# A change to a kernel

A Trainium2 kernel in raw Bass. Each change is traced through the code before it is run; then its result is given, and at the end why.

## The inputs

From the reference program:

~~~python
kernel_name = 'mk_xattn_ffn_d1_seqx_r8_78fb73'
~~~

The reference program's inputs, by name, type and shape:

~~~text
x: float32 [4, 256, 256]
itok_BxS_13_99985: int32 [4, 256]
ctx_2048: float32 [4, 256, 256]
L0_ffn_gate_w: float32 [1024, 256]
L0_ffn_gate_b: float32 [1024]
L0_ffn_val_w: float32 [1024, 256]
L0_ffn_val_b: float32 [1024]
L0_ffn_out_w: float32 [256, 1024]
L0_ffn_out_b: float32 [256]
~~~

## The kernel

This version passes the check below. Parts that the changes do not touch are left out, as marked.

~~~python
from contextlib import ExitStack
import numpy as np
import concourse.bass as bass
from concourse import mybir
ALU = mybir.AluOpType
ACT = mybir.ActivationFunctionType
AXIS_X = mybir.AxisListType.X
F32 = mybir.dt.float32
F32R = mybir.dt.float32r
BF16 = mybir.dt.bfloat16
I32 = mybir.dt.int32
P = 128
TOKENS, D = 1024, 256
E, F = 4, 256
HIDDEN = 4 * D
VOCAB = 12500
PER_EXPERT = VOCAB // E
TILES = TOKENS // P
GROUPS = 2
GT = TILES // GROUPS
GN = GT * P
KD = D // P
KH = HIDDEN // P
FB = F // P
UNITS = GROUPS * E * FB
GU = E * FB
QCOLS = D + P
CH = HIDDEN // 512
EPS = 1e-5
CLIP = 1e-5
QMAX = 127.0
ROUND = 12582912.0
def unit(n):
    return n // GU, n % GU // FB, n % FB
def build(nc, x, ids, ctx_t, gate_t, val_t, out_t, gate_b, val_b, out_b, eye, out):
    with ExitStack() as stack:
        def sb(name, shape, dt):
            return stack.enter_context(nc.sbuf_tensor(name, shape, dt))
        def sem(name):
            return stack.enter_context(nc.semaphore(name))
        x_sb = sb("x_sb", [P, TILES, D], F32)
        ids_sb = sb("ids_sb", [P, TOKENS], I32)
        ident = sb("ident", [P, P], F32)
        ident_bf = sb("ident_bf", [P, P], BF16)
        ones = sb("ones", [P, P], F32)
        ctx_sb = sb("ctx_sb", [P, E, KD, F], F32)
        ctx_hi = sb("ctx_hi", [P, E, KD, F], F32R)
        ctx_lo = sb("ctx_lo", [P, E, KD, F], F32R)
        ge = sb("ge", [P, E - 1, TOKENS], BF16)
        mask = sb("mask", [P, E - 1, TOKENS], BF16)
        minus_half = sb("minus_half", [P, GT], F32)
        stats = sb("stats", [P, TILES, 6], F32)
# ... lines 53 to 58 stand in the diff
        silu = sb("silu", [P, 2, GN], F32)
        silu_masked = sb("silu_masked", [P, 2, GN], F32)
        gu = sb("gu", [P, 2, GN], F32)
# ... lines 62 to 69 stand in the diff
        inv_gamma = sb("inv_gamma", [P, 3], F32)
        above = sb("above", [P, 2048], BF16)
        w_q = sb("w_q", [P, 3, 2048], BF16)
        bias_sb = sb("bias_sb", [P, 2, KH], F32)
        bias_n = sb("bias_n", [P, 2, KH], F32)
        bias_r = sb("bias_r", [P, 2, KH], F32)
        bias_r2 = sb("bias_r2", [P, 2, KH], F32)
        bias_part = sb("bias_part", [P, 3, 2, KH], BF16)
        bias_rows = sb("bias_rows", [P, 2 * HIDDEN], BF16)
        out_b_sb = sb("out_b_sb", [P, D], F32)
        x1 = sb("x1", [P, TILES, D], F32)
        x1b = sb("x1b", [P, TILES, D], F32)
        stats2 = sb("stats2", [P, TILES, 6], F32)
        mean_var2 = sb("mean_var2", [P, TILES, 2], F32)
        var_eps2 = sb("var_eps2", [P, TILES], F32)
        rstd2 = sb("rstd2", [P, TILES], F32)
        h2 = h
        h2_max = sb("h2_max", [P, TILES], F32)
        step_x = sb("step_x", [P, TILES], F32)
        scale_x = sb("scale_x", [P, TILES], F32)
        scale_r = sb("scale_r", [P, TILES], F32)
        scale_r2 = sb("scale_r2", [P, TILES], F32)
        deq = sb("deq", [P, TILES, 2], F32)
        q_ext = sb("q_ext", [P, TILES, QCOLS], BF16)
        qt = sb("qt", [P, TILES, KD + 1, P], BF16)
        gate_act = sb("gate_act", [P, 2, HIDDEN], F32)
        hid = sb("hid", [P, 2, HIDDEN], F32)
        hid_max = sb("hid_max", [P, TILES], F32)
        step_h = sb("step_h", [P, TILES], F32)
        scale_h = sb("scale_h", [P, TILES], F32)
        deq_out = sb("deq_out", [P, TILES], F32)
        hid_q = sb("hid_q", [P, 2, HIDDEN], BF16)
        hid_t = sb("hid_t", [P, 2, KH, P], BF16)
# ... lines 103 to 116 stand in the diff
        w_in = [sem(f"w_in{i}") for i in range(3)]
        bias_in = sem("bias_in")
        out_b_in = sem("out_b_in")
# ... lines 120 to 126 stand in the diff
        h_made = sem("h_made")
        ht_done = sem("ht_done")
        ht_hi_made = sem("ht_hi_made")
        ht_lo_made = sem("ht_lo_made")
        ctx_hi_made = sem("ctx_hi_made")
        ctx_lo_made = sem("ctx_lo_made")
# ... lines 133 to 135 left out
        gu_made = sem("gu_made")
# ... lines 137 to 139 left out
        abs_summed = sem("abs_summed")
        w_total = sem("w_total")
        gamma_chain = sem("gamma_chain")
        gamma_made = sem("gamma_made")
        above_made = sem("above_made")
        w_q_made = sem("w_q_made")
        bias_chain = sem("bias_chain")
        bias_parts = sem("bias_parts")
        bias_placed = sem("bias_placed")
        x1_made = sem("x1_made")
        x1b_made = sem("x1b_made")
        var2_ready = sem("var2_ready")
        rstd2_made = sem("rstd2_made")
        h2_made = sem("h2_made")
        scale_chain = sem("scale_chain")
        scale_x_made = sem("scale_x_made")
        deq_made = sem("deq_made")
        coef_made = sem("coef_made")
        h2_rounded = sem("h2_rounded")
        q_made = sem("q_made")
        qt_done = sem("qt_done")
        qt_made = sem("qt_made")
        gv_done = sem("gv_done")
        gate_made = sem("gate_made")
        hid_made = sem("hid_made")
        hid_chain = sem("hid_chain")
        scale_h_made = sem("scale_h_made")
        hid_rounded = sem("hid_rounded")
        hid_q_made = sem("hid_q_made")
        hidt_done = sem("hidt_done")
        hidt_made = sem("hidt_made")
        o_done = sem("o_done")
        result_made = sem("result_made")
        stored = sem("stored")
        x_v = x.rearrange("(p j) d -> p j d", p=P)
        out_v = out.rearrange("(p j) d -> p j d", p=P)
        def in_group(g):
            return slice(g * GT, (g + 1) * GT)
        def flat(ap):
            return ap.rearrange("p a b -> p (a b)")
# ... lines 180 to 199 stand in the diff
                        bias_rows[row:row + 1, i * HIDDEN:(i + 1) * HIDDEN],
                        bias_part[:, part, i, :],
                    ).then_inc(bias_placed, 16)
            for j in range(TILES):
                sp.wait_ge(result_made, j + 1)
                sp.dma_start(out_v[:, j, :], result[:, j, :]).then_inc(stored, 16)
            sp.wait_ge(stored, 16 * TILES)
        @block.gpsimd
# ... lines 208 to 247 stand in the diff
                tokens = slice(g * GN, (g + 1) * GN)
# ... lines 249 to 272 stand in the diff
            def split_ctx(e):
                act.wait_ge(ctx_in[e], 16)
                act.activation(ctx_hi[:, e, :, :], ctx_sb[:, e, :, :], ACT.Copy).then_inc(ctx_hi_made, 1)
# ... lines 276 to 298 stand in the diff
                if n < UNITS:
                    act.wait_ge(p_done, n + 1)
                    if n >= 2:
                        act.wait_ge(silu_masked_made, n - 1)
                    act.activation(silu[:, n % 2, :], p_ps[n % 2], ACT.Silu).then_inc(silu_made, 1)
                if n >= 1:
                    m = n - 1
                    act.wait_ge(gu_made, m + 1)
# ... lines 307 to 368 stand in the diff
                dve.tensor_tensor(ht_lo[:, k, tokens], ht_ps[k], ht_hi[:, k, tokens].bitcast(F32),
                                  ALU.subtract).then_inc(ht_lo_made, 1)
            def rest_ctx(e):
                dve.wait_ge(ctx_hi_made, e + 1)
                dve.tensor_tensor(flat(ctx_lo[:, e, :, :]), flat(ctx_sb[:, e, :, :]),
                                  flat(ctx_hi[:, e, :, :]).bitcast(F32), ALU.subtract).then_inc(ctx_lo_made, 1)
            def make_ge(i):
# ... lines 376 to 397 stand in the diff
                dve.wait_ge(bias_in, 32)
                for i in range(2):
                    dve.tensor_scalar(bias_n[:, i, :], bias_sb[:, i, :], inv_gamma[:, i:i + 1], -1.0,
                                      ALU.mult, ALU.mult).then_inc(bias_chain, 1)
                dve.wait_ge(bias_chain, 2)
                dve.tensor_copy(bias_part[:, 0, :, :], bias_n[:, :, :]).then_inc(bias_parts, 1)
                dve.wait_ge(bias_parts, 1)
                dve.tensor_tensor(bias_r[:, :, :], bias_n[:, :, :], bias_part[:, 0, :, :], ALU.subtract).then_inc(bias_chain, 1)
                dve.wait_ge(bias_chain, 3)
                dve.tensor_copy(bias_part[:, 1, :, :], bias_r[:, :, :]).then_inc(bias_parts, 1)
                dve.wait_ge(bias_parts, 2)
                dve.tensor_tensor(bias_r2[:, :, :], bias_r[:, :, :], bias_part[:, 1, :, :], ALU.subtract).then_inc(bias_chain, 1)
                dve.wait_ge(bias_chain, 4)
                dve.tensor_copy(bias_part[:, 2, :, :], bias_r2[:, :, :]).then_inc(bias_parts, 1)
            def add_y(g):
                dve.wait_ge(y_done, GU * (g + 1))
# ... lines 414 to 449 stand in the diff
                ins.then_inc(deq_made, 1)
            def gu_unit(n):
# ... lines 452 to 454 left out
                dve.tensor_tensor(gu[:, n % 2, :], silu_masked[:, n % 2, :], p_ps[n % 2], ALU.mult).then_inc(gu_made, 1)
            def lo_unit(n):
                dve.wait_ge(gu_hi_made, n + 1)
                if n >= 2:
# ... lines 459 to 524 stand in the diff
                for c in range(CH):
                    dve.wait_ge(gate_made, CH * j + c + 1)
                    if j >= 2:
                        dve.wait_ge(hid_q_made, j - 1)
# ... lines 529 to 534 stand in the diff
                dve.wait_ge(hid_chain, 2 * j + 1)
                dve.tensor_scalar(step_h[:, j:j + 1], hid_max[:, j:j + 1], CLIP, 1.0 / QMAX, ALU.max,
                                  ALU.mult).then_inc(hid_chain, 1)
# ... lines 538 to 554 stand in the diff
                        if k == 0:
                            pe.wait_ge(h_made, g * GT + j + 1)
                        last = pe.transpose(ht_ps[k][:, j * P:(j + 1) * P],
                                            h[:, g * GT + j, k * P:(k + 1) * P], ident[:, :])
                    last.then_inc(ht_done, 1)
            def product(n):
                g, e, fb = unit(n)
                tokens = slice(g * GN, (g + 1) * GN)
# ... lines 563 to 642 stand in the diff
                    last = pe.transpose(hidt_ps[j % 2][:, k, :], hid_q[:, j % 2, k * P:(k + 1) * P], ident_bf[:, :])
                last.then_inc(hidt_done, 1)
            def output(j):
                if j == 0:
                    pe.wait_ge(w_q_made, 12)
                    pe.wait_ge(qt_made, 2 * GROUPS)
                if j >= 2:
                    pe.wait_ge(result_made, j - 1)
                pe.wait_ge(hidt_made, j + 1)
                for k in range(KH):
# ... lines 653 to 663 stand in the diff
    import concourse.bacc as bacc
    from concourse.bass_utils import run_bass_kernel_spmd
# ... lines 666 to 669 left out
    arrays = {
        "x": lay(x.reshape(TOKENS, D)),
        "ids": lay(ids.reshape(P, TILES).T).reshape(TOKENS),
        "ctx_t": lay(ctx.transpose(0, 2, 1).reshape(E, KD, P, F).transpose(2, 0, 1, 3)),
        "gate_t": lay(gate.T.reshape(KD, P, HIDDEN).transpose(1, 0, 2)).reshape(P, KD * HIDDEN),
        "val_t": lay(val.T.reshape(KD, P, HIDDEN).transpose(1, 0, 2)).reshape(P, KD * HIDDEN),
        "out_t": lay(wo.T.reshape(KH, P, D).transpose(1, 0, 2)).reshape(P, KH * D),
# ... lines 677 to 688 left out
~~~

## The check

Each version is built for the chip and then run in the instruction-level simulator with its race detector on. The run must end, and the outputs must be finite and agree with the reference within bounds. A version can fail by a data race, a semaphore race, a deadlock, NaN or inf, wrong values, a read of memory that it has not written, or a refusal by the build. The simulator fills memory that was never written with NaN and refuses most reads of bytes that still belong to an earlier tile. The race detector takes semaphore waits and drains, with what follows from them, as order. Queue order serves between TensorE's matmuls and transposes, except in the row-tile case below; on another engine it does not order a compute instruction's write after an earlier compute instruction's read, whatever the distance. It also counts as data races, when nothing orders them, two engines on one PSUM bank and 32-partition quadrant, reads included; two matmuls from different row tiles of one tiling mode into one bank and quadrant; and two Pool instructions in which different Q7 cores both read or both write the same 16 partitions, the cores being counted from each operand's start partition. A wait on an engine's compute instruction covers its earlier compute instructions. Most reads of SBUF or PSUM bytes last written under another tensor's name are refused, padding included.

## Change 1, to the kernel above

~~~diff
--- before.py
+++ after.py
@@ -53,6 +53,8 @@
         mean_var = sb("mean_var", [P, TILES, 2], F32)
         var_eps = sb("var_eps", [P, TILES], F32)
         rstd = sb("rstd", [P, TILES], F32)
+        shift = sb("shift", [P, TILES], F32)
+        shift2 = sb("shift2", [P, TILES], F32)
         h = sb("h", [P, TILES, D], F32)
         ht_hi = sb("ht_hi", [P, KD, TOKENS], F32R)
         ht_lo = sb("ht_lo", [P, KD, TOKENS], F32R)
@@ -62,8 +64,8 @@
         gu_hi = sb("gu_hi", [P, 2, GN], F32R)
         gu_lo = sb("gu_lo", [P, 2, GN], F32R)
         w_sb = sb("w_sb", [P, 3, 2048], F32)
-        w_abs = sb("w_abs", [P, 2048], BF16)
-        w_sum = sb("w_sum", [P, 3], F32)
+        w_abs = sb("w_abs", [P, 1024], BF16)
+        w_sum = sb("w_sum", [P, 3, 2], F32)
         gamma = sb("gamma", [P, 3], F32)
         half = sb("half", [P, 3], F32)
         neg_half = sb("neg_half", [P, 3], F32)
@@ -103,14 +105,14 @@
         result = sb("result", [P, TILES, D], F32)
         bank = [stack.enter_context(nc.psum_tensor(f"bank{i}", [P, 512], F32)) for i in range(8)]
         y_ps = [bank[i][:, 0:D] for i in range(GT)]
-        gv_ps = [bank[i][:, :] for i in range(4)]
+        gv_ps = [bank[i][:, :] for i in (4, 5, 0, 1)]
         p_ps = [bank[4][:, :], bank[5][:, :]]
-        hidt_ps = [bank[4 + i][:, :].bitcast(BF16).rearrange("p (k t) -> p k t", k=KH) for i in range(2)]
+        hidt_ps = [bank[2 + i][:, :].bitcast(BF16).rearrange("p (k t) -> p k t", k=KH) for i in range(2)]
         ht_ps = [bank[6][:, :], bank[7][:, :]]
         qt_ps = [bank[6 + i][:, 0:QCOLS].bitcast(BF16).rearrange("p (j c) -> p j c", j=2) for i in range(2)]
         o_ps = [bank[6][:, 0:D], bank[7][:, 0:D]]
-        gamma_ps = bank[6][:, 508:511]
-        x_in = [sem(f"x_in{g}") for g in range(GROUPS)]
+        gamma_ps = [bank[7][:, i:i + 1] for i in range(3)]
+        x_in = [sem(f"x_in{i}") for i in range(3)]
         ids_in = sem("ids_in")
         eye_in = sem("eye_in")
         ctx_in = [sem(f"ctx_in{e}") for e in range(E)]
@@ -120,7 +122,11 @@
         consts = sem("consts")
         ident_made = sem("ident_made")
         ge_made = sem("ge_made")
+        mask0_made = sem("mask0_made")
         mask_made = sem("mask_made")
+        shift_made = sem("shift_made")
+        shift2_made = sem("shift2_made")
+        deq_out_made = sem("deq_out_made")
         ln_chain = sem("ln_chain")
         var_ready = sem("var_ready")
         rstd_made = sem("rstd_made")
@@ -180,20 +186,21 @@
         block = stack.enter_context(nc.Block())
         @block.sync
         def _(sp):
-            sp.dma_start(x_sb[:, in_group(0), :], x_v[:, in_group(0), :]).then_inc(x_in[0], 16)
+            sp.dma_start(x_sb[:, 0:2, :], x_v[:, 0:2, :]).then_inc(x_in[0], 16)
+            sp.dma_start(x_sb[:, 2:4, :], x_v[:, 2:4, :]).then_inc(x_in[1], 16)
             sp.dma_start(ident[:, :], eye).then_inc(eye_in, 16)
             sp.dma_start(ctx_sb[:, 0, :, :], ctx_t[:, 0, :, :]).then_inc(ctx_in[0], 16)
             sp.dma_start(ids_sb[:, :], ids.partition_broadcast(P)).then_inc(ids_in, 16)
             for e in range(1, E):
                 sp.dma_start(ctx_sb[:, e, :, :], ctx_t[:, e, :, :]).then_inc(ctx_in[e], 16)
-            sp.dma_start(x_sb[:, in_group(1), :], x_v[:, in_group(1), :]).then_inc(x_in[1], 16)
+            sp.dma_start(x_sb[:, in_group(1), :], x_v[:, in_group(1), :]).then_inc(x_in[2], 16)
             for i, w in enumerate((gate_t, val_t, out_t)):
                 sp.dma_start(w_sb[:, i, :], w).then_inc(w_in[i], 16)
             sp.dma_start(bias_sb[:, 0, :], gate_b).then_inc(bias_in, 16)
             sp.dma_start(bias_sb[:, 1, :], val_b).then_inc(bias_in, 16)
             sp.dma_start(out_b_sb[:, :], out_b.partition_broadcast(P)).then_inc(out_b_in, 16)
             sp.wait_ge(bias_parts, 3)
-            sp.wait_ge(consts, 4)
+            sp.wait_ge(consts, 3)
             for row, part in enumerate((0, 1, 2, 0, 1, 0)):
                 for i in range(2):
                     sp.dma_start(
@@ -208,40 +215,41 @@
         def _(pool):
             pool.memset(minus_half[:, :], -0.5).then_inc(consts, 1)
             pool.memset(ones[:, :], 1.0).then_inc(consts, 1)
-            pool.memset(q_ext[:, :, D:QCOLS], 0.0).then_inc(consts, 1)
             pool.memset(bias_rows[:, :], 0.0).then_inc(consts, 1)
-            def make_rstd(g):
-                pool.wait_ge(consts, 1)
-                pool.wait_ge(var_ready, g + 1)
-                pool.tensor_tensor(rstd[:, in_group(g)], var_eps[:, in_group(g)], minus_half[:, :],
-                                   ALU.pow).then_inc(rstd_made, 1)
-            def make_masks():
-                pool.wait_ge(ge_made, 1)
-                pool.tensor_scalar(mask[:, 0, :], ge[:, 0, :], -1.0, 1.0, ALU.mult, ALU.add).then_inc(mask_made, 1)
-            def make_mask(e):
-                pool.wait_ge(ge_made, e + 1)
-                pool.tensor_tensor(mask[:, e, :], ge[:, e - 1, :], ge[:, e, :], ALU.subtract).then_inc(mask_made, 1)
-            def make_rstd2(g):
-                pool.wait_ge(var2_ready, g + 1)
-                pool.tensor_tensor(rstd2[:, in_group(g)], var_eps2[:, in_group(g)], minus_half[:, :],
-                                   ALU.pow).then_inc(rstd2_made, 1)
+            def make_rstd(first, count, variance, result, ready, need, made):
+                pool.wait_ge(ready, need)
+                tiles = slice(first, first + count)
+                pool.tensor_tensor(result[:, tiles], variance[:, tiles], minus_half[:, 0:count],
+                                   ALU.pow).then_inc(made, 1)
             def make_x1b(g):
                 pool.wait_ge(out_b_in, 16)
-                pool.wait_ge(x1_made, GT * (g + 1))
                 for j in range(g * GT, (g + 1) * GT):
+                    pool.wait_ge(x1_made, j + 1)
                     pool.tensor_tensor(x1b[:, j, :], x1[:, j, :], out_b_sb[:, :], ALU.add).then_inc(x1b_made, 1)
-            def make_q(g):
-                pool.wait_ge(h2_rounded, GT * (g + 1))
-                pool.wait_ge(consts, 3)
-                pool.tensor_scalar(q_ext[:, in_group(g), 0:D], h2[:, in_group(g), :], -ROUND, 1.0,
+            def round_h2(j):
+                pool.wait_ge(scale_x_made, j // GT + 1)
+                pool.wait_ge(h2_made, j + 1)
+                pool.tensor_scalar(h2[:, j, :], h2[:, j, :], scale_x[:, j:j + 1], ROUND,
+                                   ALU.mult, ALU.add).then_inc(h2_rounded, 1)
+            def make_q(j):
+                pool.wait_ge(h2_rounded, j + 1)
+                pool.wait_ge(consts, 4)
+                pool.tensor_scalar(q_ext[:, j, 0:D], h2[:, j, :], -ROUND, 1.0,
                                    ALU.add, ALU.mult).then_inc(q_made, 1)
-            make_rstd(0)
-            make_masks()
+            pool.wait_ge(consts, 1)
+            make_rstd(0, 2, var_eps, rstd, var_ready, 1, rstd_made)
+            make_rstd(2, 2, var_eps, rstd, var_ready, 2, rstd_made)
+            pool.memset(q_ext[:, :, D:QCOLS], 0.0).then_inc(consts, 1)
+            pool.wait_ge(ge_made, 1)
+            pool.tensor_scalar(mask[:, 0, :], ge[:, 0, :], -1.0, 1.0, ALU.mult, ALU.add).then_inc(mask0_made, 1)
             for n in range(UNITS):
                 g, e, fb = unit(n)
                 pool.wait_ge(silu_made, n + 1)
-                pool.wait_ge(mask_made, min(e, 2) + 1)
-                if e == E - 1:
+                if e == 0:
+                    pool.wait_ge(mask0_made, 1)
+                elif e < E - 1:
+                    pool.wait_ge(mask_made, e)
+                else:
                     pool.wait_ge(ge_made, E - 1)
                 if n >= 2:
                     pool.wait_ge(gu_made, n - 1)
@@ -249,24 +257,32 @@
                 chosen = mask[:, e, tokens] if e < E - 1 else ge[:, E - 2, tokens]
                 pool.tensor_tensor(silu_masked[:, n % 2, :], silu[:, n % 2, :], chosen,
                                    ALU.mult).then_inc(silu_masked_made, 1)
-                if n in (0, 1):
-                    make_mask(n + 1)
                 if n == 2:
-                    make_rstd(1)
-                if n == 11:
-                    make_rstd2(0)
-                if n == 14:
-                    make_q(0)
-            make_rstd2(1)
-            make_q(1)
-            make_x1b(0)
-            make_x1b(1)
+                    make_rstd(GT, GT, var_eps, rstd, var_ready, 3, rstd_made)
+                if n == 10:
+                    make_rstd(0, GT, var_eps2, rstd2, var2_ready, 1, rstd2_made)
+                if n in (13, 14):
+                    for j in range(2 * (n - 13), 2 * (n - 12)):
+                        round_h2(j)
+                        make_q(j)
+            make_rstd(GT, GT, var_eps2, rstd2, var2_ready, 2, rstd2_made)
             for j in range(TILES):
+                pool.wait_ge(scale_h_made, j + 1)
+                pool.tensor_scalar(hid[:, j % 2, :], hid[:, j % 2, :], scale_h[:, j:j + 1], ROUND,
+                                   ALU.mult, ALU.add).then_inc(hid_rounded, 1)
                 pool.wait_ge(hid_rounded, j + 1)
                 if j >= 2:
                     pool.wait_ge(hidt_done, j - 1)
                 pool.tensor_scalar(hid_q[:, j % 2, :], hid[:, j % 2, :], -ROUND, 1.0,
                                    ALU.add, ALU.mult).then_inc(hid_q_made, 1)
+                if j == 0:
+                    make_x1b(0)
+                if j == 1:
+                    for t in range(GT, TILES):
+                        round_h2(t)
+                        make_q(t)
+                if j == 2:
+                    make_x1b(1)
         @block.scalar
         def _(act):
             nc.scalar.preload_act_table(ACT.Silu)
@@ -276,23 +292,22 @@
             def split_ht(g, k):
                 act.wait_ge(ht_done, KD * g + k + 1)
                 act.activation(ht_hi[:, k, g * GN:(g + 1) * GN], ht_ps[k], ACT.Copy).then_inc(ht_hi_made, 1)
-            def sum_weights(i):
+            def sum_weights(i, c):
                 act.wait_ge(w_in[i], 16)
-                if i:
-                    act.wait_ge(abs_summed, i)
-                act.activation(w_abs[:, :], w_sb[:, i, :], ACT.Abs, accum_out=w_sum[:, i:i + 1]).then_inc(abs_summed, 1)
-            def round_h2(g):
-                act.wait_ge(scale_x_made, g + 1)
-                act.wait_ge(h2_made, GT * (g + 1))
-                for j in range(g * GT, (g + 1) * GT):
-                    act.activation(h2[:, j, :], h2[:, j, :], ACT.Copy, bias=ROUND,
-                                   scale=scale_x[:, j:j + 1]).then_inc(h2_rounded, 1)
+                if i + c:
+                    act.wait_ge(abs_summed, 2 * i + c)
+                act.activation(w_abs[:, :], w_sb[:, i, c * 1024:(c + 1) * 1024], ACT.Abs,
+                               accum_out=w_sum[:, i, c:c + 1]).then_inc(abs_summed, 1)
+            def norm(j, source, rs, sh, target, made):
+                act.activation(target[:, j, :], source[:, j, :], ACT.Identity, scale=rs[:, j:j + 1],
+                               bias=sh[:, j:j + 1]).then_inc(made, 1)
             def copy_qt(g, b):
                 act.wait_ge(qt_done, 2 * g + b + 1)
                 j = g * GT + 2 * b
                 act.activation(qt[:, j:j + 2, :, :].rearrange("p j k t -> p (j k t)"),
                                flat(qt_ps[b]), ACT.Copy).then_inc(qt_made, 1)
             split_ctx(0)
+            split_ctx(1)
             split_ht(0, 0)
             split_ht(0, 1)
             for n in range(UNITS + 1):
@@ -307,62 +322,74 @@
                     if m >= 2:
                         act.wait_ge(y_done, m - 1)
                     act.activation(gu_hi[:, m % 2, :], gu[:, m % 2, :], ACT.Copy).then_inc(gu_hi_made, 1)
-                if n < 3:
-                    split_ctx(n + 1)
-                if n in (4, 5):
-                    split_ht(1, n - 4)
-                if n in (6, 7, 8):
-                    sum_weights(n - 6)
-                if n == 13:
-                    round_h2(0)
-                if n == 15:
+                if n == 0:
+                    split_ctx(2)
+                    split_ctx(3)
+                if n in (1, 2):
+                    sum_weights(0, n - 1)
+                if n in (3, 4):
+                    act.wait_ge(shift_made, 1)
+                    for j in range(GT + 2 * (n - 3), GT + 2 * (n - 2)):
+                        norm(j, x_sb, rstd, shift, h, h_made)
+                if n == 5:
+                    split_ht(1, 0)
+                    split_ht(1, 1)
+                if n in (6, 7):
+                    sum_weights(1, n - 6)
+                if n in (8, 9):
+                    sum_weights(2, n - 8)
+                if n in (11, 12):
+                    act.wait_ge(shift2_made, 1)
+                    for j in range(2 * (n - 11), 2 * (n - 10)):
+                        norm(j, x1, rstd2, shift2, h2, h2_made)
+                if n == 16:
                     copy_qt(0, 0)
                     copy_qt(0, 1)
-            round_h2(1)
-            copy_qt(1, 0)
-            copy_qt(1, 1)
-            def gate_chunk(j, c):
-                act.wait_ge(gv_done, CH * j + c + 1)
-                act.wait_ge(deq_made, j // GT + 1)
-                if j >= 2:
-                    act.wait_ge(hid_made, CH * (j - 2) + c + 1)
-                act.activation(gate_act[:, j % 2, c * 512:(c + 1) * 512], gv_ps[2 * c], ACT.Silu,
-                               scale=deq[:, j, 0:1]).then_inc(gate_made, 1)
-            for j in range(TILES + 1):
-                if j < TILES:
-                    gate_chunk(j, 0)
-                    gate_chunk(j, 1)
-                if j >= 1:
-                    m = j - 1
-                    act.wait_ge(hidt_done, m + 1)
-                    if m >= 2:
-                        act.wait_ge(o_done, m - 1)
-                    act.activation(hid_t[:, m % 2, :, :], hidt_ps[m % 2], ACT.Copy).then_inc(hidt_made, 1)
-                if j < TILES:
-                    act.wait_ge(scale_h_made, j + 1)
-                    if j >= 2:
-                        act.wait_ge(hid_q_made, j - 1)
-                    act.activation(hid[:, j % 2, :], hid[:, j % 2, :], ACT.Copy, bias=ROUND,
-                                   scale=scale_h[:, j:j + 1]).then_inc(hid_rounded, 1)
+            for j in range(TILES + 2):
+                for c in range(CH):
+                    if j < TILES:
+                        act.wait_ge(gv_done, CH * j + c + 1)
+                        act.wait_ge(deq_made, j // GT + 1)
+                        if j >= 2:
+                            act.wait_ge(hid_made, CH * (j - 2) + c + 1)
+                        act.activation(gate_act[:, j % 2, c * 512:(c + 1) * 512], gv_ps[2 * c], ACT.Silu,
+                                       scale=deq[:, j, 0:1]).then_inc(gate_made, 1)
+                    if c == 0 and j >= 2:
+                        m = j - 2
+                        act.wait_ge(hidt_done, m + 1)
+                        if m >= 2:
+                            act.wait_ge(o_done, m - 1)
+                        act.activation(hid_t[:, m % 2, :, :], hidt_ps[m % 2], ACT.Copy).then_inc(hidt_made, 1)
+                    if c == 0 and j == 2:
+                        copy_qt(1, 0)
+                        copy_qt(1, 1)
+                if j == 0:
+                    act.wait_ge(shift2_made, 2)
+                    for t in range(GT, TILES):
+                        norm(t, x1, rstd2, shift2, h2, h2_made)
         @block.vector
         def _(dve):
-            chain = {"ln": 0, "gamma": 0, "bias": 0, "scale": 0, "hid": 0}
-            def norm_stats(g, source, st, mv, ve, ready):
-                for j in range(g * GT, (g + 1) * GT):
-                    if st is stats2:
-                        dve.wait_ge(x1_made, j + 1)
+            count = {"ln": 0}
+            def stats_of(tiles, source, st, ready=None):
+                for j in tiles:
+                    if ready is not None:
+                        dve.wait_ge(ready, j + 1)
                     dve.bn_stats(st[:, j, :], source[:, j, :]).then_inc(ln_chain, 1)
-                for j in range(GT):
-                    dve.wait_ge(ln_chain, chain["ln"] + j + 1)
-                    dve.bn_aggr(mv[:, g * GT + j, :], st[:, g * GT + j, :]).then_inc(ln_chain, 1)
-                chain["ln"] += 2 * GT
-                dve.wait_ge(ln_chain, chain["ln"])
-                dve.tensor_scalar(ve[:, in_group(g)], mv[:, in_group(g), 1], EPS, None, ALU.add).then_inc(ready, 1)
-            def make_h(g):
-                dve.wait_ge(rstd_made, g + 1)
-                for j in range(g * GT, (g + 1) * GT):
-                    dve.tensor_scalar(h[:, j, :], x_sb[:, j, :], mean_var[:, j, 0:1], rstd[:, j:j + 1],
-                                      ALU.subtract, ALU.mult).then_inc(h_made, 1)
+                    count["ln"] += 1
+            def variance_of(tiles, st, mv, ve, ready):
+                before = count["ln"]
+                for i, j in enumerate(tiles):
+                    dve.wait_ge(ln_chain, before - len(tiles) + i + 1)
+                    dve.bn_aggr(mv[:, j, :], st[:, j, :]).then_inc(ln_chain, 1)
+                count["ln"] += len(tiles)
+                dve.wait_ge(ln_chain, count["ln"])
+                tiles = slice(tiles[0], tiles[-1] + 1)
+                dve.tensor_scalar(ve[:, tiles], mv[:, tiles, 1], EPS, None, ALU.add).then_inc(ready, 1)
+            def shift_of(g, mv, rs, sh, ready, need, made):
+                dve.wait_ge(ready, need)
+                tiles = in_group(g)
+                dve.scalar_tensor_tensor(sh[:, tiles], mv[:, tiles, 0], -1.0, rs[:, tiles],
+                                         ALU.mult, ALU.mult).then_inc(made, 1)
             def rest_ht(g, k):
                 tokens = slice(g * GN, (g + 1) * GN)
                 dve.wait_ge(ht_hi_made, KD * g + k + 1)
@@ -376,22 +403,27 @@
                 dve.wait_ge(ids_in, 16)
                 dve.tensor_scalar(ge[:, i, :], ids_sb[:, :], float((i + 1) * PER_EXPERT), None,
                                   ALU.is_ge).then_inc(ge_made, 1)
-            def make_gamma():
-                dve.wait_ge(w_total, 1)
-                dve.tensor_scalar(gamma[:, :], gamma_ps, 1.0 / (HIDDEN * D), CLIP, ALU.mult,
+            def make_mask(e):
+                dve.wait_ge(ge_made, e + 1)
+                dve.tensor_tensor(mask[:, e, :], ge[:, e - 1, :], ge[:, e, :], ALU.subtract).then_inc(mask_made, 1)
+            def make_gamma(i):
+                dve.wait_ge(w_total, i + 1)
+                dve.tensor_scalar(gamma[:, i:i + 1], gamma_ps[i], 1.0 / (HIDDEN * D), CLIP, ALU.mult,
                                   ALU.max).then_inc(gamma_chain, 1)
-                dve.wait_ge(gamma_chain, 1)
-                dve.tensor_scalar(half[:, :], gamma[:, :], 0.5, None, ALU.mult).then_inc(gamma_chain, 1)
-                dve.tensor_scalar(neg_half[:, :], gamma[:, :], -0.5, None, ALU.mult).then_inc(gamma_chain, 1)
-                dve.reciprocal(inv_gamma[:, :], gamma[:, :]).then_inc(gamma_chain, 1)
-            def find_above(i):
-                dve.wait_ge(gamma_chain, 4)
+                dve.wait_ge(gamma_chain, i + 1)
+                dve.tensor_scalar(half[:, i:i + 1], gamma[:, i:i + 1], 0.5, None, ALU.mult).then_inc(gamma_made, 1)
+                dve.tensor_scalar(neg_half[:, i:i + 1], gamma[:, i:i + 1], -0.5, None, ALU.mult).then_inc(gamma_made, 1)
+                dve.reciprocal(inv_gamma[:, i:i + 1], gamma[:, i:i + 1]).then_inc(gamma_made, 1)
+            def find_above(i, c):
+                dve.wait_ge(gamma_made, 3 * (i + 1))
                 if i:
                     dve.wait_ge(w_q_made, 4 * i)
-                dve.tensor_scalar(above[:, :], w_sb[:, i, :], half[:, i:i + 1], None, ALU.is_gt).then_inc(above_made, 1)
+                part = slice(c * 1024, (c + 1) * 1024)
+                dve.tensor_scalar(above[:, part], w_sb[:, i, part], half[:, i:i + 1], None,
+                                  ALU.is_gt).then_inc(above_made, 1)
             def quantise(i, c):
                 part = slice(c * 512, (c + 1) * 512)
-                dve.wait_ge(above_made, i + 1)
+                dve.wait_ge(above_made, 2 * i + c // 2 + 1)
                 dve.scalar_tensor_tensor(w_q[:, i, part], w_sb[:, i, part], neg_half[:, i:i + 1], above[:, part],
                                          ALU.is_lt, ALU.subtract).then_inc(w_q_made, 1)
             def split_bias():
@@ -414,36 +446,31 @@
                 for j in range(GT):
                     t = g * GT + j
                     dve.tensor_tensor(x1[:, t, :], x_sb[:, t, :], y_ps[j], ALU.add).then_inc(x1_made, 1)
+            def find_max(g, half_of):
+                tiles = slice(g * GT + 2 * half_of, g * GT + 2 * half_of + 2)
+                dve.wait_ge(h2_made, tiles.stop)
+                dve.tensor_reduce(h2_max[:, tiles], h2[:, tiles, :], AXIS_X, ALU.max,
+                                  apply_absolute_value=True).then_inc(scale_chain, 1)
             def scales_x(g):
                 tiles = in_group(g)
-                dve.wait_ge(rstd2_made, g + 1)
-                for j in range(g * GT, (g + 1) * GT):
-                    dve.tensor_scalar(h2[:, j, :], x1[:, j, :], mean_var2[:, j, 0:1], rstd2[:, j:j + 1],
-                                      ALU.subtract, ALU.mult).then_inc(h2_made, 1)
-                dve.wait_ge(h2_made, GT * (g + 1))
-                c = 6 * g
-                dve.tensor_reduce(h2_max[:, tiles], h2[:, tiles, :], AXIS_X, ALU.max,
-                                  apply_absolute_value=True).then_inc(scale_chain, 1)
-                dve.wait_ge(scale_chain, c + 1)
+                c = 7 * g + 2
+                dve.wait_ge(scale_chain, c)
                 dve.tensor_scalar(step_x[:, tiles], h2_max[:, tiles], CLIP, 1.0 / QMAX, ALU.max,
                                   ALU.mult).then_inc(scale_chain, 1)
-                dve.wait_ge(scale_chain, c + 2)
+                dve.wait_ge(scale_chain, c + 1)
                 dve.reciprocal(scale_x[:, tiles], step_x[:, tiles]).then_inc(scale_x_made, 1)
-            def coefficients(g):
-                tiles = in_group(g)
-                c = 6 * g
-                dve.wait_ge(consts, 3)
+                dve.wait_ge(consts, 4)
                 dve.wait_ge(scale_x_made, g + 1)
                 def spread(ap, n):
                     return ap[:, tiles].unsqueeze(2).to_broadcast([P, GT, n])
                 dve.tensor_copy(q_ext[:, tiles, D:D + 3], spread(scale_x, 3)).then_inc(scale_chain, 1)
+                dve.wait_ge(scale_chain, c + 2)
+                dve.tensor_tensor(scale_r[:, tiles], scale_x[:, tiles], q_ext[:, tiles, D], ALU.subtract).then_inc(scale_chain, 1)
                 dve.wait_ge(scale_chain, c + 3)
-                dve.tensor_tensor(scale_r[:, tiles], scale_x[:, tiles], q_ext[:, tiles, D], ALU.subtract).then_inc(scale_chain, 1)
+                dve.tensor_copy(q_ext[:, tiles, D + 3:D + 5], spread(scale_r, 2)).then_inc(scale_chain, 1)
                 dve.wait_ge(scale_chain, c + 4)
-                dve.tensor_copy(q_ext[:, tiles, D + 3:D + 5], spread(scale_r, 2)).then_inc(scale_chain, 1)
+                dve.tensor_tensor(scale_r2[:, tiles], scale_r[:, tiles], q_ext[:, tiles, D + 3], ALU.subtract).then_inc(scale_chain, 1)
                 dve.wait_ge(scale_chain, c + 5)
-                dve.tensor_tensor(scale_r2[:, tiles], scale_r[:, tiles], q_ext[:, tiles, D + 3], ALU.subtract).then_inc(scale_chain, 1)
-                dve.wait_ge(scale_chain, c + 6)
                 dve.tensor_copy(q_ext[:, tiles, D + 5], scale_r2[:, tiles]).then_inc(coef_made, 1)
                 for i in range(2):
                     ins = dve.tensor_scalar(deq[:, tiles, i], step_x[:, tiles], gamma[:, i:i + 1], -1.0, ALU.mult, ALU.mult)
@@ -459,66 +486,92 @@
                     dve.wait_ge(y_done, n - 1)
                 dve.tensor_tensor(gu_lo[:, n % 2, :], gu[:, n % 2, :], gu_hi[:, n % 2, :].bitcast(F32),
                                   ALU.subtract).then_inc(gu_lo_made, 1)
-            dve.wait_ge(x_in[0], 16)
-            norm_stats(0, x_sb, stats, mean_var, var_eps, var_ready)
+            first, second = [0, 1], [2, 3]
+            for i, tiles in enumerate((first, second)):
+                dve.wait_ge(x_in[i], 16)
+                stats_of(tiles, x_sb, stats)
+                variance_of(tiles, stats, mean_var, var_eps, var_ready)
+            rest_ctx(0)
+            for i, tiles in enumerate((first, second)):
+                dve.wait_ge(rstd_made, i + 1)
+                for j in tiles:
+                    dve.tensor_scalar(h[:, j, :], x_sb[:, j, :], mean_var[:, j, 0:1], rstd[:, j:j + 1],
+                                      ALU.subtract, ALU.mult).then_inc(h_made, 1)
             make_ge(0)
-            make_h(0)
+            rest_ht(0, 0)
+            rest_ht(0, 1)
+            rest_ctx(1)
             dve.wait_ge(eye_in, 16)
             dve.tensor_copy(ident_bf[:, :], ident[:, :]).then_inc(ident_made, 1)
-            rest_ctx(0)
-            rest_ht(0, 0)
-            rest_ht(0, 1)
-            make_ge(1)
-            make_ge(2)
+            between = {
+                0: lambda: make_ge(1),
+                1: lambda: rest_ctx(2),
+                2: lambda: stats_of([6, 7], x_sb, stats),
+                3: lambda: make_ge(2),
+                4: lambda: find_above(0, 0),
+                5: lambda: quantise(0, 0),
+                6: lambda: rest_ht(1, 1),
+                7: lambda: quantise(0, 2),
+                8: lambda: find_above(1, 0),
+                9: lambda: stats_of(first, x1, stats2, x1_made),
+                10: lambda: variance_of([0, 1, 2, 3], stats2, mean_var2, var_eps2, var2_ready),
+                11: lambda: quantise(1, 1),
+                12: lambda: quantise(1, 3),
+                13: lambda: find_max(0, 1),
+            }
+            def behind(n):
+                if n == 0:
+                    make_mask(1)
+                if n == 1:
+                    dve.wait_ge(x_in[2], 16)
+                    stats_of([4, 5], x_sb, stats)
+                if n == 2:
+                    variance_of([4, 5, 6, 7], stats, mean_var, var_eps, var_ready)
+                    rest_ctx(3)
+                if n == 3:
+                    make_mask(2)
+                    shift_of(1, mean_var, rstd, shift, rstd_made, 3, shift_made)
+                    make_gamma(0)
+                if n == 4:
+                    find_above(0, 1)
+                if n == 5:
+                    rest_ht(1, 0)
+                if n == 6:
+                    quantise(0, 1)
+                if n == 7:
+                    quantise(0, 3)
+                    make_gamma(1)
+                if n == 8:
+                    add_y(0)
+                if n == 9:
+                    stats_of(second, x1, stats2, x1_made)
+                    split_bias()
+                if n == 10:
+                    find_above(1, 1)
+                    quantise(1, 0)
+                    shift_of(0, mean_var2, rstd2, shift2, rstd2_made, 1, shift2_made)
+                if n == 11:
+                    quantise(1, 2)
+                if n == 12:
+                    find_max(0, 0)
+                    make_gamma(2)
+                if n == 13:
+                    scales_x(0)
+                if n == 14:
+                    find_above(2, 0)
+                    find_above(2, 1)
             for n in range(UNITS):
-                if n < 3:
-                    rest_ctx(n + 1)
                 gu_unit(n)
-                if n == 1:
-                    dve.wait_ge(x_in[1], 16)
-                    norm_stats(1, x_sb, stats, mean_var, var_eps, var_ready)
-                if n == 3:
-                    make_h(1)
-                if n in (5, 6):
-                    rest_ht(1, n - 5)
+                if n in between:
+                    between[n]()
                 lo_unit(n)
-                if n == 9:
-                    add_y(0)
-                if n == 10:
-                    norm_stats(0, x1, stats2, mean_var2, var_eps2, var2_ready)
-                if n == 8:
-                    make_gamma()
-                if n == 12:
-                    scales_x(0)
-                    coefficients(0)
-                if n == 13:
-                    split_bias()
-                if n == 11:
-                    find_above(0)
-                if n == 12:
-                    quantise(0, 0)
-                    quantise(0, 1)
-                if n == 13:
-                    quantise(0, 2)
-                    quantise(0, 3)
-                if n == 14:
-                    find_above(1)
-                    quantise(1, 0)
-                if n == 15:
-                    quantise(1, 1)
-                    quantise(1, 2)
-                    quantise(1, 3)
-            find_above(2)
-            for c in range(4):
-                quantise(2, c)
+                behind(n)
             add_y(1)
-            norm_stats(1, x1, stats2, mean_var2, var_eps2, var2_ready)
-            scales_x(1)
-            coefficients(1)
+            stats_of([4, 5, 6, 7], x1, stats2, x1_made)
+            variance_of([4, 5, 6, 7], stats2, mean_var2, var_eps2, var2_ready)
             def finish(j):
                 dve.wait_ge(o_done, j + 1)
-                if j == 0:
-                    dve.wait_ge(x1b_made, TILES)
+                dve.wait_ge(x1b_made, j + 1)
                 dve.scalar_tensor_tensor(result[:, j, :], o_ps[j % 2], deq_out[:, j:j + 1], x1b[:, j, :],
                                          ALU.mult, ALU.add).then_inc(result_made, 1)
             for j in range(TILES):
@@ -529,6 +582,8 @@
                     part = slice(c * 512, (c + 1) * 512)
                     dve.scalar_tensor_tensor(hid[:, j % 2, part], gv_ps[2 * c + 1], deq[:, j, 1:2],
                                              gate_act[:, j % 2, part], ALU.mult, ALU.mult).then_inc(hid_made, 1)
+                    if c == 0 and j >= 3:
+                        finish(j - 3)
                 dve.wait_ge(hid_made, CH * (j + 1))
                 dve.tensor_reduce(hid_max[:, j:j + 1], hid[:, j % 2, :], AXIS_X, ALU.max,
                                   apply_absolute_value=True).then_inc(hid_chain, 1)
@@ -538,17 +593,24 @@
                 dve.wait_ge(hid_chain, 2 * j + 2)
                 dve.reciprocal(scale_h[:, j:j + 1], step_h[:, j:j + 1]).then_inc(scale_h_made, 1)
                 dve.tensor_scalar(deq_out[:, j:j + 1], step_h[:, j:j + 1], gamma[:, 2:3], -1.0, ALU.mult,
-                                  ALU.mult).then_inc(deq_made, 1)
-                if j >= 1:
-                    dve.wait_ge(deq_made, GROUPS + j)
-                    finish(j - 1)
-            dve.wait_ge(deq_made, GROUPS + TILES)
-            finish(TILES - 1)
+                                  ALU.mult).then_inc(deq_out_made, 1)
+                if j == 0:
+                    shift_of(1, mean_var2, rstd2, shift2, rstd2_made, 2, shift2_made)
+                    for c in range(4):
+                        quantise(2, c)
+                if j == 1:
+                    find_max(1, 0)
+                    find_max(1, 1)
+                    scales_x(1)
+            dve.wait_ge(deq_out_made, TILES)
+            for j in range(TILES - 3, TILES):
+                finish(j)
         @block.tensor
         def _(pe):
             def transpose_h(g):
                 if g:
                     pe.wait_ge(ht_lo_made, KD * g)
+                    pe.wait_ge(gamma_chain, 1)
                 pe.wait_ge(eye_in, 16)
                 for k in range(KD):
                     for j in range(GT):
@@ -563,80 +625,75 @@
                 if n >= 2:
                     pe.wait_ge(gu_made, n - 1)
                 pe.wait_ge(ctx_hi_made, e + 1)
-                pe.wait_ge(ht_hi_made, KD * (g + 1))
-                pe.wait_ge(ctx_lo_made, e + 1)
-                pe.wait_ge(ht_lo_made, KD * (g + 1))
-                terms = [(w, m, k) for w, m in ((ctx_hi, ht_hi), (ctx_lo, ht_hi), (ctx_hi, ht_lo)) for k in range(KD)]
-                for i, (w, m, k) in enumerate(terms):
-                    last = pe.matmul(p_ps[n % 2], w[:, e, k, fb * P:(fb + 1) * P], m[:, k, tokens],
-                                     start=(i == 0), stop=(i == len(terms) - 1))
+                terms = ((ctx_hi, ht_hi), (ctx_lo, ht_hi), (ctx_hi, ht_lo))
+                for i, (w, moving) in enumerate(terms):
+                    for k in range(KD):
+                        if i == 0:
+                            pe.wait_ge(ht_hi_made, KD * g + k + 1)
+                        if i == 1:
+                            pe.wait_ge(ctx_lo_made, e + 1)
+                        if i == 2:
+                            pe.wait_ge(ht_lo_made, KD * g + k + 1)
+                        last = pe.matmul(p_ps[n % 2], w[:, e, k, fb * P:(fb + 1) * P], moving[:, k, tokens],
+                                         start=(i + k == 0), stop=(i == 2 and k == KD - 1))
                 last.then_inc(p_done, 1)
             def project(n):
                 g, e, fb = unit(n)
                 first, final = n % GU == 0, n % GU == GU - 1
-                if first and g:
-                    pe.wait_ge(x1_made, GT * g)
                 pe.wait_ge(gu_lo_made, n + 1)
                 for j in range(GT):
+                    if first and g:
+                        pe.wait_ge(x1_made, j + 1)
                     tokens = slice(j * P, (j + 1) * P)
                     pe.matmul(y_ps[j], gu_hi[:, n % 2, tokens], ctx_hi[:, e, fb, :], start=first, stop=False)
                     pe.matmul(y_ps[j], gu_hi[:, n % 2, tokens], ctx_lo[:, e, fb, :], start=False, stop=False)
                     last = pe.matmul(y_ps[j], gu_lo[:, n % 2, tokens], ctx_hi[:, e, fb, :], start=False, stop=final)
                 last.then_inc(y_done, 1)
-            def transpose_q(g):
-                pe.wait_ge(q_made, g + 1)
+            def total_weights(i):
+                pe.wait_ge(abs_summed, 2 * (i + 1))
+                pe.wait_ge(ht_lo_made, KD * GROUPS if i else KD)
+                if i == 2:
+                    pe.wait_ge(gamma_chain, 2)
+                pe.wait_ge(consts, 2)
+                for c in range(2):
+                    last = pe.matmul(gamma_ps[i], ones[:, :], w_sum[:, i, c:c + 1], start=(c == 0), stop=(c == 1))
+                last.then_inc(w_total, 1)
+            def transpose_q(g, b):
+                pe.wait_ge(q_made, g * GT + 2 * b + 2)
                 pe.wait_ge(coef_made, g + 1)
                 pe.wait_ge(ident_made, 1)
+                pe.wait_ge(gamma_chain, 3)
                 if g:
                     pe.wait_ge(qt_made, 2 * g)
-                for b in range(2):
-                    for j in range(2):
-                        for k in range(KD + 1):
-                            last = pe.transpose(qt_ps[b][:, j, k * P:(k + 1) * P],
-                                                q_ext[:, g * GT + 2 * b + j, k * P:(k + 1) * P], ident_bf[:, :])
-                    last.then_inc(qt_done, 1)
-            transpose_h(0)
-            product(0)
-            product(1)
-            for n in range(UNITS):
-                if n + 2 < UNITS:
-                    if n + 2 == GU:
-                        pass
-                    product(n + 2)
-                project(n)
-                if n == 2:
-                    transpose_h(1)
-                if n == 7:
-                    pe.wait_ge(abs_summed, 3)
-                    pe.wait_ge(ht_lo_made, KD * GROUPS)
-                    pe.wait_ge(consts, 2)
-                    pe.matmul(gamma_ps, ones[:, :], w_sum[:, :], start=True, stop=True).then_inc(w_total, 1)
-                if n == 13:
-                    pe.wait_ge(gamma_chain, 1)
-                    transpose_q(0)
-            transpose_q(1)
+                for j in range(2):
+                    for k in range(KD + 1):
+                        last = pe.transpose(qt_ps[b][:, j, k * P:(k + 1) * P],
+                                            q_ext[:, g * GT + 2 * b + j, k * P:(k + 1) * P], ident_bf[:, :])
+                last.then_inc(qt_done, 1)
             gate_val = [w_q[:, i, :].rearrange("p (k n) -> p k n", k=KD) for i in range(2)]
             w_out = w_q[:, 2, :].rearrange("p (k n) -> p k n", k=KH)
-            def gate_value(j):
-                for c in range(CH):
-                    if j == 0:
-                        pe.wait_ge(x1_made, TILES)
-                        pe.wait_ge(w_q_made, 8)
-                        pe.wait_ge(bias_placed, 16 * 12)
-                    else:
-                        pe.wait_ge(hid_made, CH * (j - 1) + c + 1)
-                    pe.wait_ge(qt_made, j // 2 + 1)
-                    cols = slice(c * 512, (c + 1) * 512)
-                    for i in range(2):
-                        for k in range(KD):
-                            pe.matmul(gv_ps[2 * c + i], qt[:, j, k, :], gate_val[i][:, k, cols],
-                                      start=(k == 0), stop=False)
-                        last = pe.matmul(gv_ps[2 * c + i], qt[:, j, KD, :],
-                                         bias_rows[:, i * HIDDEN + c * 512:i * HIDDEN + (c + 1) * 512],
-                                         start=False, stop=True)
-                    last.then_inc(gv_done, 1)
+            def gate_value(j, c):
+                if j == 0 and c == 0:
+                    pe.wait_ge(gu_made, UNITS)
+                    pe.wait_ge(w_q_made, 8)
+                    pe.wait_ge(bias_placed, 16 * 12)
+                elif j == 0:
+                    pe.wait_ge(x1_made, GT + 2)
+                else:
+                    pe.wait_ge(hid_made, CH * (j - 1) + c + 1)
+                pe.wait_ge(qt_made, j // 2 + 1)
+                for i in range(2):
+                    for k in range(KD):
+                        pe.matmul(gv_ps[2 * c + i], qt[:, j, k, :], gate_val[i][:, k, c * 512:(c + 1) * 512],
+                                  start=(k == 0), stop=False)
+                    last = pe.matmul(gv_ps[2 * c + i], qt[:, j, KD, :],
+                                     bias_rows[:, i * HIDDEN + c * 512:i * HIDDEN + (c + 1) * 512],
+                                     start=False, stop=True)
+                last.then_inc(gv_done, 1)
             def transpose_hidden(j):
-                if j >= 2:
+                if j < 2:
+                    pe.wait_ge(x1_made, TILES)
+                else:
                     pe.wait_ge(hidt_made, j - 1)
                 pe.wait_ge(hid_q_made, j + 1)
                 for k in range(KH):
@@ -653,11 +710,38 @@
                     last = pe.matmul(o_ps[j % 2], hid_t[:, j % 2, k, :], w_out[:, k, :],
                                      start=(k == 0), stop=(k == KH - 1))
                 last.then_inc(o_done, 1)
-            gate_value(0)
+            transpose_h(0)
+            product(0)
+            product(1)
+            for n in range(UNITS - 1):
+                if n + 2 < UNITS:
+                    product(n + 2)
+                project(n)
+                if n == 2:
+                    total_weights(0)
+                if n == 3:
+                    transpose_h(1)
+                if n == 6:
+                    total_weights(1)
+                if n == 9:
+                    total_weights(2)
+                if n == 13:
+                    transpose_q(0, 0)
+                    transpose_q(0, 1)
+            gate_value(0, 0)
+            project(UNITS - 1)
+            gate_value(0, 1)
+            gate_value(1, 0)
+            gate_value(1, 1)
             for j in range(TILES):
-                if j + 1 < TILES:
-                    gate_value(j + 1)
+                if j + 2 < TILES:
+                    gate_value(j + 2, 0)
+                if j == 0:
+                    transpose_q(1, 0)
+                    transpose_q(1, 1)
                 transpose_hidden(j)
+                if j + 2 < TILES:
+                    gate_value(j + 2, 1)
                 output(j)
 def kernel(x, itok_BxS_13_99985, ctx_2048, L0_ffn_gate_w, L0_ffn_gate_b, L0_ffn_val_w, L0_ffn_val_b,
            L0_ffn_out_w, L0_ffn_out_b):
~~~

### Trace

1. Hunks in order.
   - `shift`, `shift2` are added as `[P, TILES]` F32. `w_abs` shrinks to 1024 columns and `w_sum` becomes `[P, 3, 2]`.
   - PSUM: `gv_ps` moves to banks 4, 5, 0, 1, `hidt_ps` to banks 2 and 3, and `gamma_ps` to columns 0 to 2 of bank 7.
   - Semaphores: three `x_in`, plus `mask0_made`, `shift_made`, `shift2_made`, `deq_out_made`.
   - Sync: x is loaded in three pieces, and the `consts` wait drops to 3.
   - Pool: `make_rstd` is generalised, `round_h2` arrives, masks 1 and 2 leave, and rounding of `hid` arrives.
   - ScalarE: `sum_weights` goes by halves, `norm` is new, and the unit loop is rescheduled.
   - VectorE: stats are split, `shift_of`, `make_mask`, `make_gamma(i)` and `find_max` appear, and the loop has `between` and `behind`.
   - TensorE: the waits of `product` are split, `total_weights` is added, and the gate/value work is interleaved.

2. Prologue. Pool counts `consts` as minus_half 1, ones 2, bias_rows 3, and later q_ext 4. Sync waits for 3 before placing bias rows, which covers `bias_rows`. `round_h2` and `make_q` use `consts` 4, as does `scales_x`. `make_rstd` follows `pool.wait_ge(consts, 1)`, so `minus_half` is written first. These counts match their readers.

3. Group 0 start. VectorE raises `var_ready` to 1 and 2, and Pool raises `rstd_made` to 1 and 2. VectorE then runs `rest_ctx(0)`, which needs `ctx_hi_made` 1; ScalarE supplies that in `split_ctx(0)` with only `ctx_in[0]` before it. Four `h_made` follow, so `transpose_h(0)` runs and gives `ht_done` 1 and 2. ScalarE reads bank 6 and then bank 7 in `split_ht`, and `rest_ht` follows each through `ht_hi_made`. The start proceeds.

4. Units 0 and 1. ScalarE iteration 0 does silu(0), `split_ctx(2)` and `split_ctx(3)`. Iteration 1 does silu(1), `gu_hi(0)` and `sum_weights(0, 0)`. VectorE unit 0 does `gu_unit(0)`, `make_ge(1)`, `lo_unit(0)` (needs `gu_hi_made` 1, from ScalarE iteration 1) and `make_mask(1)`. A pattern is visible here: `m = n - 1` means that `gu_hi` of unit u is issued in ScalarE iteration u + 1.

5. Unit 2. ScalarE iteration 2 does silu(2), `gu_hi(1)` and `sum_weights(0, 1)`. VectorE unit 2 does `gu_unit(2)`, `stats_of([6, 7], ...)`, then `lo_unit(2)`, which needs `gu_hi_made` 3, from ScalarE iteration 3. Then `behind(2)` runs `variance_of([4, 5, 6, 7], ...)`, taking `var_ready` to 3, and `rest_ctx(3)`. Pool, after silu_masked(2), runs the third `make_rstd`, giving `rstd_made` 3. Does ScalarE iteration 3 reach `gu_hi(2)` before any new wait? Yes: the silu and the `gu_hi` activation stand above the new `if n in (3, 4)`.

6. ScalarE iteration 3 after `gu_hi(2)`: `gu_hi_made` is now at 3. The next lines are `if n in (3, 4):` and `act.wait_ge(shift_made, 1)`. Who raises `shift_made`? The only call that passes it is `shift_of(1, mean_var, rstd, shift, rstd_made, 3, shift_made)`, in `behind(n)` under `if n == 3`.

7. Can VectorE get to `behind(3)`? Its loop is `gu_unit(n)`, `between[n]()`, `lo_unit(n)`, `behind(n)`.
   - `gu_unit(3)` needs the masked silu of unit 3. Pool reaches that after its third `make_rstd`, which has `var_ready` 3 from `behind(2)`; it proceeds.
   - `between[3]` is `make_ge(2)`, needing only `ids_in`.
   - `lo_unit(3)` begins with `dve.wait_ge(gu_hi_made, n + 1)`, that is 4.
   - `gu_hi_made` 4 comes from m = 3, in ScalarE iteration 4, behind the `shift_made` wait of iteration 3 on the same in-order queue.

8. The cycle is therefore: ScalarE waits for `shift_made` 1; VectorE must pass `lo_unit(3)` to give it; `lo_unit(3)` waits for `gu_hi_made` 4; ScalarE must leave iteration 3 to give that. Could another engine break it? `gu_hi_made` is incremented only by the ScalarE activation, and `shift_made` only by `shift_of`. The Trainium skill's PSUM page calls the ScalarE and VectorE queues strict FIFO, so neither engine runs the later instruction past its wait. Lines left out of `gu_unit` can only add waits ahead of its multiply; they cannot remove the one in `lo_unit`.

9. Does the similar `shift2` pair show the same fault? `shift_of(0, mean_var2, ...)` is in `behind(10)`, after `lo_unit(10)`, which needs `gu_hi_made` 11. That is m = 10, issued in ScalarE iteration 11 above the wait `shift2_made` 1 under `n in (11, 12)`. That pair is one iteration later and has no cycle, so the off-by-one is confined to the group 1 pair.

10. Remaining places, briefly.
    - `total_weights(0)` writes bank 7 after `ht_lo_made` 2; `transpose_h(1)` waits for `gamma_chain` 1, so column 0 is read before being overwritten.
    - Pool's `round_h2(0)` in unit 13 waits for `scale_x_made` 1 from `behind(13)`. `lo_unit(13)` there needs `gu_hi_made` 14, for which silu_masked(13) is already issued ahead on Pool, so there is no cycle.
    - `gate_value(0, 0)` writes banks 4 and 5 after `gu_made` 16, the last read of the `p_ps` banks. The later chunk on banks 0 and 1 waits for `x1_made` 6, the second tile of group 1.
    - `hidt_ps` on banks 2 and 3 waits for `x1_made` 8.

11. Weighing: the cycle in steps 6 to 8 does not depend on timing. It holds on every schedule and is met at unit 3, before group 1 is normalised and long before any output is stored. No earlier conflict was found in the prologue or units 0 to 2. The forecast is a stop with ScalarE held on `shift_made` and VectorE on `gu_hi_made`, and TensorE, Pool and Sync then stalling behind them.

Verdict before the run: it deadlocks (chance of passing: 3 in 100).

### Result

The version deadlocked.

~~~text
DeadlockException: Deadlock detected!
simulate(): machine quiescent with 31 timeline(s) still parked — deadlock:
  core 0 I-1111: parked on SemWait { wait: SyncWait { sync_type: semaphore, id: 136, ant_name: Some("gu_lo_made"), wait_mode: sem_ge_imm, wait_value: Some(4), wait_reg: None }, receive_overhead_ns: 29 }
  core 0 I-129: parked on SemWait { wait: SyncWait { sync_type: semaphore, id: 132, ant_name: Some("silu_made"), wait_mode: sem_ge_imm, wait_value: Some(5), wait_reg: None }, receive_overhead_ns: 8 }
  core 0 I-321: parked on SemWait { wait: SyncWait { sync_type: semaphore, id: 119, ant_name: Some("shift_made"), wait_mode: sem_ge_imm, wait_value: Some(1), wait_reg: None }, receive_overhead_ns: 8 }
~~~

## Trying a fix

Steps 6 to 8 found this fault. I-321 is ScalarE on `shift_made` 1, I-129 Pool on `silu_made` 5, and I-1111 TensorE's `project(3)` on `gu_lo_made` 4. The message prints three of 31 parked timelines; VectorE's wait on `gu_hi_made` 4 is not among them.

~~~diff
--- before.py
+++ after.py
@@ -508,5 +508,5 @@
                 1: lambda: rest_ctx(2),
                 2: lambda: stats_of([6, 7], x_sb, stats),
-                3: lambda: make_ge(2),
+                3: lambda: (make_ge(2), shift_of(1, mean_var, rstd, shift, rstd_made, 3, shift_made)),
                 4: lambda: find_above(0, 0),
                 5: lambda: quantise(0, 0),
@@ -531,5 +531,4 @@
                 if n == 3:
                     make_mask(2)
-                    shift_of(1, mean_var, rstd, shift, rstd_made, 3, shift_made)
                     make_gamma(0)
                 if n == 4:
~~~

`shift_of` now precedes `lo_unit(3)`. It needs `rstd_made` 3, which Pool raises before the masked silu of unit 3 that `gu_unit(3)` awaits, so the cycle is gone. ScalarE's four `norm` calls then let `transpose_h(1)` finish before `split_ht(1, 0)`. No count changes. The printed waits of later units and of the gate/value phase trace through without another cycle; the remaining risk is a race or refusal that the early stop hid. Chance of passing: 88 in 100.

The patched version passed the check.

The run confirms that the patch cures the cycle in the simulator; it was not run on a chip. No wait is loosened, and all the work moved to ScalarE stays there. What it gives up is that `lo_unit(3)` now stands behind `shift_of` and its wait for `rstd_made` 3. The forecast's claim that `gu_unit(3)` awaits the masked silu rests on left-out lines. No other place needed mending.

## Why change 1 failed

The rule comes from the code: on two in-order queues, two waits deadlock when each stands ahead of the increment that the other needs; one of them alone standing so closes no cycle. Before the change, VectorE normalised group 1 itself in `make_h(1)`, and ScalarE first waited on that work, through `ht_done`, in `split_ht(1, 0)` of trip 4, after `gu_hi` of unit 3. The Trainium skill's PSUM page calls the ScalarE and VectorE queues strict FIFO, so a chip would hang too (not run).

The trace in hindsight. The trace's forecast was right and its cause is the real one. Steps 6 to 8 decided it, and their counts hold. One step is false, harmlessly. Step 2 says "`round_h2` and `make_q` use `consts` 4"; `round_h2` waits on `scale_x_made` and `h2_made` only, and the wait `pool.wait_ge(consts, 4)` stands in `make_q`. Step 9 holds: the wait for `shift2_made` 1 comes after `gu_hi` of unit 10, and the patched version leaves that pair unchanged. Step 7 on `gu_unit(3)` and step 8's remark on it touch left-out lines, but the cycle rests on `lo_unit`. The passing check clears step 10's places in the simulator only.

To carry over. When work moves to another engine inside a software-pipelined loop, list for each new wait the loop trip of its increment, then check every wait that the producing engine meets before it against the trip in which the waiting engine supplies it; here `gu_hi` runs one ScalarE trip late.
